# A change to a kernel

A Trainium2 kernel in raw Bass. Each change is traced through the code before it is run; then its result is given, and at the end why.

## The inputs

From the reference program:

~~~python
kernel_name = 'mk_gps_d2_gnn_r8_4cd7da'
~~~

The reference program's inputs, by name, type and shape:

~~~text
x: float32 [1024, 512]
src: int32 [33792]
dst: int32 [33792]
edge_attr_64: float32 [33792, 64]
L0_gnn_Wq: float32 [512, 512]
L0_gnn_bq: float32 [512]
L0_gnn_Wk: float32 [512, 512]
L0_gnn_bk: float32 [512]
L0_gnn_Wv: float32 [512, 512]
L0_gnn_bv: float32 [512]
L0_mix_w_qkv: float32 [512, 1536]
L0_mix_w_out: float32 [512, 512]
L0_mix_b_out: float32 [512]
L0_ffn_switch_w: float32 [16, 512]
L0_ffn_switch_b: float32 [16]
L0_ffn_expert_w: float32 [16, 512, 512]
L0_ffn_expert_b: float32 [16, 512]
L1_gnn_u: float32 [1, 16]
L1_gnn_W1: float32 [576, 1024]
L1_gnn_b1: float32 [1024]
L1_gnn_W2: float32 [1024, 512]
L1_gnn_b2: float32 [512]
L1_mix_base_centers: float32 [8, 16, 64]
L1_mix_center_deltas: float32 [8, 16, 64]
L1_mix_log_scales: float32 [8, 16]
L1_mix_log_amps: float32 [8, 16]
L1_mix_movement_scale_param: float32 [1]
L1_mix_temperature: float32 [1]
L1_mix_qkv_w: float32 [1536, 512]
L1_mix_out_w: float32 [512, 512]
L1_ffn_router_w: float32 [64, 512]
L1_ffn_w1: float32 [256, 512]
L1_ffn_b1: float32 [256]
L1_ffn_w2: float32 [512, 256]
L1_ffn_b2: float32 [512]
~~~

## The kernel

This version passes the check below. Parts that the changes do not touch are left out, as marked.

~~~python
from contextlib import ExitStack
import numpy as np
import concourse.bass as bass
from concourse import mybir
F32 = mybir.dt.float32
F32R = mybir.dt.float32r
I32 = mybir.dt.int32
BF16 = mybir.dt.bfloat16
U32 = mybir.dt.uint32
U16 = mybir.dt.uint16
I16 = mybir.dt.int16
ALU = mybir.AluOpType
ACT = mybir.ActivationFunctionType
AX = mybir.AxisListType.X
P = 128
N = 1024
D = 512
T = N // P
C = D // P
HALF = N // 2
TH = T // 2
# ... lines 22 to 24 left out
NCH = EDGES // CHUNK
# ... lines 26 to 35 left out
LOADS = 4
EDGE_RING = LOADS * 4
# ... lines 38 to 43 left out
E2 = 64
CAP2 = 512
HID = 1024
FFN = 256
HEADS = 8
PAIRS = HEADS // 2
HD = D // HEADS
# ... lines 51 to 56 left out
BIG = 3.0e38
ATT_SCALE = float(1.0 / np.sqrt(np.float32(D)))
MIX_SCALE = 1.0 / float(np.sqrt(HD)) / N
K_ID, K_TRI, K_IOTA, K_ONE = 0, 128, 256, 384
K_TOK, K_REV16, K_REV64, K_LOQ, K_LOK, K_CUP, K_CDN = 512, 520, 536, 600, 601, 602, 668
# ... lines 62 to 116 left out
    for step in routed_attention_steps():
# ... lines 118 to 137 left out
        for th in range(2):
# ... lines 139 to 146 left out
    for step in splat_steps():
# ... lines 148 to 157 left out
    for step in attention_steps():
        if step[0] in ("mT", "oU", "oT"):
# ... lines 160 to 167 left out
        elif step in LAST_BANKS:
            add(*step, bank=LAST_BANKS[step])
    return jobs
def routed_attention_steps():
    between = {(5, 1): [("xT", 1, 0), ("xT", 1, 1)], (6, 0): [("xT", 1, 2), ("xT", 1, 3)],
               (7, 0): [("lT", 0, 0)], (8, 0): [("rt0", 0)]}
    steps = []
# ... lines 175 to 183 left out
F_ORDER = [(0, 0), (1, 0), (0, 1), (1, 1)]
ROUTED = 2
# ... lines 186 to 190 left out
def splat_steps():
    steps = []
    for c in range(PAIRS + 1):
        logits = [("L", c - 1, it, jh) for it in range(T) for jh in range(2)] if c else []
# ... lines 195 to 201 left out
        for i, (job, count) in enumerate(zip(work, behind)):
            steps.append(job)
            steps += logits[:count]
            logits = logits[count:]
# ... lines 206 to 210 left out
    for step in splat_steps():
# ... lines 212 to 214 left out
        if step[0] in ("p", "V1", "mT"):
# ... lines 216 to 227 left out
def attention_steps():
    steps = []
    lag = 3
    for n in range(UNITS + lag):
        if n < UNITS:
            steps.append(("E", n))
        if n >= lag and (n - lag) % T == 0 and n >= lag + 2 * T and (n - lag) // T - 2 != 2 * PAIRS - 3:
            steps.append(("oT", (n - lag) // T - 2))
        if n >= lag:
            steps.append(("O", n - lag))
        if n == 1:
            steps.append(("mT", PAIRS - 1))
        group, place = divmod(n - lag, T)
        if group > 0 and place == 2:
            steps.append(("oU", group - 1))
        if group > 0 and place == 3:
            steps.append(("oN", group - 1))
        if group == 2 * PAIRS - 1 and place == 4:
            steps.append(("oT", group - 1))
# ... lines 247 to 262 stand in the diff
           ("W2b", 1, ("HW", 0, 1, 3)), ("Lq", 0, ("H", 1, 1, 3)), ("Lk", 1, ("HW", 1, 1, 3)),
           ("Lv", 0, ("p", "q", 3, 1)), ("Lo", 1, ("p", "k", 3, 1)), ("F", 0, ("O", 7, 1))]
ROW_LOADS = [(0, 2), (2, 8), (8, 16)]
GROUPS = [((0, 2), (2, 4), (4, 6), (6, 8)), ((0, 4), (4, 7), (7, 8)), ((0, 2), (2, 4), (4, 8)), ((0, 4), (4, 7), (7, 8))]
def build(nc, a):
    jobs = plan_jobs()
    index = {name: i for i, (name, _) in enumerate(jobs)}
    assert len(index) == len(jobs)
    bank_of = dict(jobs)
# ... lines 272 to 275 left out
    windex = {name: i for i, (name, _, _) in enumerate(WEIGHTS)}
    stage_of, place_of, loads = {}, {}, [0] * 4
    for name, _, _ in WEIGHTS:
        stage_of[name] = {"W1a": 2, "W2a": 3, "F": 0}.get(name, (loads[0] + loads[1]) % 2)
# ... lines 280 to 283 left out
    with ExitStack() as ctx:
        def sb(name, shape, dt=F32):
            return ctx.enter_context(nc.sbuf_tensor(name, shape, dt))
        def f32(ap):
            return ap[:].bitcast(F32)
        def sem(name):
            return ctx.enter_context(nc.semaphore(name))
        xn = sb("xn", [P, T, D])
        arena_at = -(-nc.sbuf_base // 32) * 32
        arena = sb("arena", [P, 4 * T * D + 6 * P])
        wraw_at = -(-nc.sbuf_base // 32) * 32
        wraw = sb("wraw", [P, 2, C * D])
        slot = [sb(f"slot{i}", [P, 2, C, D], F32R) for i in range(4)]
        xT = [sb(f"xT{i}", [P, 2, C, HALF], F32R) for i in range(2)]
# ... lines 298 to 302 left out
        rowa, rowb = rows[:, 0:D], rows[:, D:2 * D]
# ... lines 304 to 310 left out
        tri = kst[:, K_TRI:K_TRI + P]
        ones = kst[:, K_ONE:K_ONE + P]
        edges = arena[:, 0:EDGE_RING * EK * EA].rearrange("p (c k d) -> p c k d", k=EK, d=EA)
        AW = T * D
        xres = arena[:, 0:AW].rearrange("p (t d) -> p t d", t=T)
# ... lines 316 to 323 left out
        VW = T * HEADS * (HD + 1)
# ... lines 325 to 332 left out
        big6 = arena[:, AW:AW + 8 * D].rearrange("p (r t e) -> p r t e", r=8, t=T)
        csquare = gath[:, 0, :]
        flat = xn[:, :, :].rearrange("p t d -> p (t d)")
# ... lines 336 to 356 left out
        staging = [wraw[:, 0, :], wraw[:, 1, :]] + [xn[:, TH * i:TH * (i + 1), :].rearrange("p t d -> p (t d)") for i in range(2)]
# ... lines 358 to 373 left out
        mv = cols[:, 48:64].rearrange("p (t s) -> p t s", t=T)
        rstd = cols[:, 64:72]
        c_a, c_b, c_c, c_d, c_e, c_f, c_g, c_h = (cols[:, 72 + 8 * i:80 + 8 * i] for i in range(8))
# ... lines 377 to 380 left out
        bias_hl = nc.alloc_sbuf_tensor_at("bias_hl", [P, 2, 2 * C], F32R, offset=arena_at + 4 * (AW + D))
        bias_product, bias_sum = cols[:, 88:92], cols[:, 92:93]
        f1c = cols[:, 168:170]
        means = cols[:, 160:168]
        negc = cols[:, 173:174]
        sbrow = sb("sbrow", [P, EXPERTS])
# ... lines 387 to 394 stand in the diff
        rwT = dstf[:, :, :].rearrange("p c k -> p (c k)")[:, 0:C * E2].rearrange("p (c e) -> p c e", c=C)
        par = dstf[:, :, :].rearrange("p c k -> p (c k)")[:, 192:192 + 10 * PAIRS].rearrange("p (r c) -> p r c", c=PAIRS)
        mx = key[:, 8 * T:12 * T].bitcast(F32).rearrange("p (c b t) -> p c b t", c=2, b=2)
        def dram(name, shape, dt=F32):
            return nc.dram_tensor(name, shape, dt, kind="Internal").ap()
# ... lines 400 to 402 left out
        mdram = dram("row_maxima", (PAIRS, 2, 2, N))
        mm_done = sem("mm_done")
        evicted = [sem(f"evicted{b}") for b in range(8)]
        hi_done = sem("hi_done")
        w_in = [sem(f"w_in{i}") for i in range(4)]
        w_hi = sem("w_hi")
        w_split = sem("w_split")
# ... lines 410 to 437 left out
        std_ready = sem("std_ready")
        xn_ready = sem("xn_ready")
# ... lines 440 to 443 left out
        logit_ready = sem("logit_ready")
        router_hi = sem("router_hi")
        router_split = sem("router_split")
        lexp_done = sem("lexp_done")
        onehot_ready = sem("onehot_ready")
# ... lines 449 to 462 left out
        rowb_in = sem("rowb_in")
# ... lines 464 to 478 left out
        p_lo = sem("p_lo")
        p_used = sem("p_used")
        m_stored = sem("m_stored")
        m_in = sem("m_in")
        o_ready = sem("o_ready")
# ... lines 484 to 489 stand in the diff
        out_sent = sem("out_sent")
        def side_number(step):
            _, side, c, th = step
            return 4 * c + 2 * "qk".index(side) + th
        def side_step(kind, i):
            return (kind, "qk"[i // 2 % 2], i // 4, i % 2)
        def finished(eng, *name):
            eng.wait_ge(mm_done, index[name] + 1)
        def emptied(eng, *name):
            eng.wait_ge(evicted[bank_of[name]], turn_of[name] + 1)
        def group_number(layer, g):
            return sum(len(x) for x in GROUPS[:layer]) + g
        def at(*name):
            return bank[:, bank_of[name], :]
# ... lines 504 to 554 left out
        def mirror(eng, v, copy):
            for part_ in range(2):
# ... lines 557 to 561 left out
                ins.then_inc(evicted[bank_of[("GT", part_, v)]], 1)
# ... lines 563 to 578 left out
        def _(sp):
            xv = a["x"].rearrange("(t p) d -> p t d", p=P)
            for i in range(4):
                sp.dma_start(xn[:, 2 * i:2 * i + 2, :], xv[:, 2 * i:2 * i + 2, :]).then_inc(x_in[i], 16)
# ... lines 583 to 620 left out
            def load_edges(j):
                lo = EDGE_RING // LOADS * j
                hi = min(lo + EDGE_RING // LOADS, NCH)
# ... lines 624 to 650 left out
            sp.dma_start(xres, a["x"].rearrange("(t p) d -> p t d", p=P)).then_inc(xres_in, 16)
            finished(sp, "segT", 1)
            sp.dma_start(rowa, a["L0_gnn_bv"].rearrange("(a d) -> a d", a=1).to_broadcast([P, D])).then_inc(rows_in, 16)
            sp.dma_start(rowb, a["L0_mix_b_out"].rearrange("(a d) -> a d", a=1).to_broadcast([P, D])).then_inc(rows_in, 16)
# ... lines 655 to 658 left out
            def load_rows(group):
                lo, hi = ROW_LOADS[group]
                rows = f32(slot[2 + lo // 8])[0:CAPR, :, :, :].rearrange("p v c d -> p (v c) d")[:, lo % 8:lo % 8 + hi - lo, :]
                sp.dma_start(rows, xbuf[lo * CAPR:hi * CAPR].rearrange("(e p) d -> p e d", p=CAPR)).then_inc(xb_in[group], 16)
# ... lines 663 to 670 left out
            sp.dma_start(par[:, 8, 0:1], a["L1_mix_movement_scale_param"].rearrange("(a b) -> a b", a=1).to_broadcast([P, 1])).then_inc(par_in, 16)
            sp.dma_start(par[:, 8, 1:2], a["L1_mix_temperature"].rearrange("(a b) -> a b", a=1).to_broadcast([P, 1])).then_inc(par_in, 16)
            sp.wait_ge(bias_added, 1)
            sp.dma_start(rowa, a["L1_gnn_b2"].rearrange("(a d) -> a d", a=1).to_broadcast([P, D])).then_inc(rowa_in, 16)
            sp.dma_start(rowb, a["L1_ffn_b2"].rearrange("(a d) -> a d", a=1).to_broadcast([P, D])).then_inc(rowb_in, 16)
# ... lines 676 to 702 left out
            sp.wait_ge(w_split, windex["Lo"] + 1)
            sp.dma_start(rwT, a["rwT"].rearrange("(c p) e -> p c e", p=P)).then_inc(rw_in, 16)
            ov = a["out"].rearrange("(t p) d -> t p d", p=P)
            for t in range(T):
                sp.wait_ge(y_ready, t + 1)
                sp.dma_start(ov[t], xres[:, t, :]).then_inc(out_sent, 16)
            sp.wait_ge(out_sent, 16 * T)
        @blk.gpsimd
        def _(pool):
# ... lines 712 to 716 left out
            pool.dma_start(base.rearrange("p v c -> p c v"), spand.rearrange("(a c) v -> a c v", a=1).to_broadcast([P, NCH, SPANS])).then_inc(base_in, 16)
            pool.wait_ge(buf_cleared, 16)
            for t in range(T):
                pool.wait_ge(route_ready, 1 + t // TH)
                pool.wait_ge(xn_ready, T + t + 1)
                pool.indirect_dma_start(xbuf, bass.IndirectOffsetOnAxis(ap=idx[:, 0, t:t + 1], axis=0),
                                        xn[:, t, :], None).then_inc(rows_sent, 16)
            for e in range(EXPERTS):
                if e >= 4:
                    emptied(pool, "eY", e - 4)
                pool.dma_start(eb[e % 4], a["L0_ffn_expert_b"][e:e + 1].to_broadcast([CAPR, D])).then_inc(eb_in[e % 4], 16)
# ... lines 728 to 735 left out
            pool.wait_ge(xn_ready, 3 * T)
            for t in range(T):
                pool.tensor_tensor(xres[:, t, :], xres[:, t, :], xn[:, t, :], ALU.add).then_inc(rows_added, 1)
                pool.wait_ge(rows_added, 2 * t + 1)
                pool.tensor_tensor(xres[:, t, :], xres[:, t, :], rowa, ALU.add).then_inc(rows_added, 1)
            for i in range(4 * PAIRS):
                pool.wait_ge(sq_hi, i + 1)
                pool.tensor_tensor(split_sq[:, i % 4, 1], raw_sq[:, i % 4], f32(split_sq[:, i % 4, 0]), ALU.subtract).then_inc(sq_lo, 1)
            pool.wait_ge(w_split, windex["Lv"] + 1)
            pool.wait_ge(sq_lo, 4 * PAIRS)
            pool.memset(f32(lone_keys)[64:128], 0.0).then_inc(keys_zeroed, 1)
            pool.wait_ge(keys_zeroed, 1)
            for c in range(PAIRS):
                finished(pool, "L", c, T - 1, 1)
                if c >= 2:
                    finished(pool, "E", 2 * T * (c - 1) - 1)
                both = slot[3][0:64, c // 2, 2 * (c % 2):2 * (c % 2) + 2, :].rearrange("p a i -> p (a i)")
# ... lines 753 to 759 stand in the diff
        @blk.tensor
        def _(pe):
            def open_bank(*name):
                if turn_of[name]:
                    pe.wait_ge(evicted[bank_of[name]], turn_of[name])
                return at(*name)
            def close(ins):
                ins.then_inc(mm_done, 1)
            def mm3(out, L, R, start, stop, **kw):
                pe.matmul(out, L[1], R[0], start=start, stop=False, **kw)
                pe.matmul(out, L[0], R[0], start=False, stop=False, **kw)
                return pe.matmul(out, L[0], R[1], start=False, stop=stop, **kw)
            def turn_rows(layer, t):
                pe.wait_ge(xn_ready, layer * T + t + 1)
# ... lines 774 to 781 left out
            def product(name, L, R, ks=C, waits=None):
# ... lines 783 to 790 left out
            def last_router_logits():
                for th in range(2):
                    for t in range(th * TH, (th + 1) * TH):
                        turn_rows(3, t)
                    pe.wait_ge(router_split, 2)
# ... lines 796 to 828 left out
            pe.wait_ge(w_split, windex["mWk"] + 1)
# ... lines 830 to 834 left out
            pe.wait_ge(w_split, windex["mWv"] + 1)
# ... lines 836 to 842 left out
            pe.wait_ge(w_split, windex["mWo"] + 1)
# ... lines 844 to 846 left out
            pe.wait_ge(w_split, windex["mWqT"] + 1)
# ... lines 848 to 853 left out
            pe.wait_ge(w_split, windex["WqT"] + 1)
# ... lines 855 to 857 left out
            def key_weight(k):
                if k == 0:
                    pe.wait_ge(half_split, 1)
                elif k == TWO:
                    pe.wait_ge(w_split, windex["WkT"] + 1)
# ... lines 863 to 1020 left out
            for hh in range(2):
                for th in range(2):
                    pe.wait_ge(w_split, windex[("W1a", "W1b")[hh]] + 1)
# ... lines 1024 to 1036 left out
                    pe.wait_ge(w_split, windex[("W2a", "W2b")[hh]] + 1)
# ... lines 1038 to 1050 left out
            def logits(step):
# ... lines 1052 to 1069 left out
            for step in splat_steps():
                if step[0] == "p":
                    _, side, c, th = step
                    n = "qk".index(side)
                    if c == 0:
                        pe.wait_ge(w_split, windex[("Lq", "Lk")[n]] + 1)
                    product(step, lambda k: sl(n, k, c * P, c * P + P), lambda k: hl(xT[th], k))
                elif step[0] == "d2":
# ... lines 1078 to 1080 left out
                    o = open_bank(*step)
                    pe.matmul(o, onesblk[:, :], split_sq[:, i % 4, 0, 1], start=True, stop=False)
                    pe.matmul(o, onesblk[:, :], split_sq[:, i % 4, 1, 1], start=False, stop=False)
                    close(mm3(o, [at_[:, c, :] for at_ in centers], [split_sq[:, i % 4, v, 0] for v in range(2)], False, True))
                elif step[0] == "L":
                    logits(step)
                elif step[0] == "mT":
                    turn_maxima(step)
                elif step[0] == "V1":
                    if step[1] == 0:
# ... lines 1091 to 1097 stand in the diff
                if step == ("E", 1):
                    emptied(pe, "V1", 5)
                if step == ("O", 0):
                    for t in range(T):
                        emptied(pe, "V1", t)
                    pe.wait_ge(vone_set, 1)
                if step[0] == "mT":
                    turn_maxima(step)
                elif step[0] == "oU":
                    g = step[1]
                    for b in range(2):
                        emptied(pe, "O", g, b)
# ... lines 1110 to 1146 left out
                elif step[0] == "X3":
                    t = step[1]
                    if t == 0:
                        pe.wait_ge(w_split, windex["Lo"] + 1)
# ... lines 1151 to 1158 left out
                elif step[0] == "lT":
                    th = step[2]
                    pe.wait_ge(router_split, 2)
                    for t in range(th * TH, (th + 1) * TH):
                        emptied(pe, "xT", 3, t)
                    o = open_bank(*step)
                    for k in range(C):
                        ins = mm3(o[0:E2, :], hl(rwP, k), hl(xT[th], k), k == 0, k == C - 1)
                    close(ins)
                elif step[0] == "rt1":
                    o = open_bank("rt1")
                    for t in range(T):
                        if t % TH == 0:
                            emptied(pe, "lT", 1, t // TH)
                        ins = pe.transpose(o[:, t * E2:(t + 1) * E2], lT[1][:, chunk(t)], ident[0:E2, 0:E2])
                    close(ins)
                elif step[0] == "F1":
# ... lines 1176 to 1192 stand in the diff
        def used(eng, n):
            if last_of_group(n):
                finished(eng, "O", n // T, 1)
            else:
                eng.wait_ge(p_used, n // T * (T - 1) + n % T + 1)
# ... lines 1198 to 1203 left out
        def _(act):
            steps = [0]
            def link(ins):
                steps[0] += 1
                ins.then_inc(achain, 1)
                act.wait_ge(achain, steps[0])
            def split_weight(name):
                i = windex[name]
                _, s, after = WEIGHTS[i]
                act.wait_ge(w_in[stage_of[name]], 16 * (place_of[name] + (2 if name == "F" else 1)))
                if after:
                    finished(act, *after)
                act.activation(slot[s][:, 0, :, :].rearrange("p c d -> p (c d)"), staging[stage_of[name]], ACT.Copy).then_inc(w_hi, 1)
            def hi(name, **kw):
                (h, _), src = target(name)
                finished(act, *name)
                act.activation(h, src, kw.pop("func", ACT.Copy), **kw).then_inc(hi_done, 1)
            def deviation(layer, g):
                w = slice(*GROUPS[layer][g])
                act.wait_ge(var_ready, group_number(layer, g) + 1)
                act.activation(rstd[:, w], rstd[:, w], ACT.Sqrt).then_inc(std_ready, 1)
# ... lines 1225 to 1251 left out
            act.wait_ge(w_in[stage_of["WkT"]], 16 * (place_of["WkT"] + 1))
            raw = staging[stage_of["WkT"]].rearrange("p (c d) -> p c d", c=C)
            act.activation(slot[2][:, 0, 0:TWO, :], raw[:, 0:TWO], ACT.Copy).then_inc(half_hi, 1)
            act.activation(slot[2][:, 0, TWO:C, :], raw[:, TWO:C], ACT.Copy).then_inc(w_hi, 1)
            def copy_edges(r, ring):
                act.activation(ecopy[:, r, :, 0:EA], edges[:, ring], ACT.Copy).then_inc(edges_copied, 1)
            emptied(act, "R")
            def middle(i, name):
# ... lines 1260 to 1269 left out
                elif name[0] == "S":
                    _, it, jh = name
                    if (it, jh) == (0, 0):
                        split_weight("Wv")
                        act.wait_ge(small_in, 80)
                        act.activation(swP[:, 0], swT[:, :, :], ACT.Copy).then_inc(router_hi, 1)
                    finished(act, *name)
                    act.activation(scores[:, it, jh * HALF:(jh + 1) * HALF], at(*name), ACT.Identity,
                                   bias=rcol[:, it:it + 1], scale=ATT_SCALE).then_inc(evicted[bank_of[name]], 1)
# ... lines 1279 to 1300 left out
            def exponentials(t):
                act.wait_ge(masked, t + 1)
                act.activation(scores[:, t, :], scores[:, t, :], ACT.Exp, bias=c_a[:, t:t + 1],
                               accum_out=c_b[:, t:t + 1]).then_inc(exp_done, 1)
# ... lines 1305 to 1328 left out
            act.wait_ge(logit_ready, 1)
            act.activation(tail[:, 1], tail[:, 1], ACT.Exp).then_inc(lexp_done, 1)
            act.wait_ge(par_in, 64)
            act.activation(par[:, 2:4, :], par[:, 0:2, :], ACT.Exp).then_inc(par_exp, 1)
            act.activation(par[:, 9, 0:1], par[:, 8, 0:1], ACT.Exp, scale=-1.0).then_inc(par_exp, 1)
            def expert_high(e, half):
# ... lines 1335 to 1339 left out
                act.activation(slot[e % 2][:, 0, part_, :], ering[:, e % WRING, part_, :], ACT.Copy).then_inc(ew_hi, 1)
# ... lines 1341 to 1345 left out
            for e in range(EXPERTS):
# ... lines 1347 to 1349 left out
                act.activation(xbT[e % 2][:, 0], at("eT", e)[:, 0:C * CAPR].rearrange("p (c s) -> p c s", c=C), ACT.Copy).then_inc(xb_hi, 1)
# ... lines 1351 to 1377 left out
            for step in splat_steps():
                if step[0] == "p":
# ... lines 1380 to 1387 left out
                    act.activation(raw_sq[:, i % 4, 1], at(*step), ACT.Square).then_inc(evicted[bank_of[step]], 1)
                    emptied(act, *step)
                    act.activation(split_sq[:, i % 4, 0], raw_sq[:, i % 4], ACT.Copy).then_inc(sq_hi, 1)
                    if step == ("p", "q", PAIRS - 1, 1):
                        split_weight("Lv")
                elif step[0] == "d2":
# ... lines 1394 to 1400 left out
                    w = pring[:, i % 4, 0:HALF]
                    act.activation(w, at(*step), ACT.Exp,
                                   bias=par[:, 5, c:c + 1], scale=par[:, 4, c:c + 1]).then_inc(evicted[bank_of[step]], 1)
                    emptied(act, *step)
                    if side == "q":
                        link(act.activation(w, w, ACT.Identity, scale=par[:, 6, c:c + 1]))
                    act.activation(pring[:, i % 4, HALF:2 * HALF].bitcast(F32R), w, ACT.Copy).then_inc(wh_ready, 1)
                elif step[0] == "V1":
                    hi(step)
            def p_high(n):
                emptied(act, "E", n)
                if n >= 3:
                    used(act, n - 3)
# ... lines 1414 to 1419 stand in the diff
                    n = step[1]
                    finished(act, *step)
                    if n >= 3:
                        act.wait_ge(p_lo, n - 2)
                    b = bank_of[step]
                    act.activation(pexp[:, n % 3], bank[:, b:b + 2, :], ACT.Exp).then_inc(evicted[b], 1)
# ... lines 1426 to 1429 left out
                if step[0] == "O" and last_of_group(step[1]):
# ... lines 1431 to 1433 left out
                    for b in range(2):
                        finished(act, "O", g, b)
                        act.activation(otmp[:, b, :], bank[0:HD + 1, 6 + b, :], ACT.Copy).then_inc(evicted[6 + b], 1)
                if step[0] == "oT":
                    hi(step)
                if step == ("E", 3 * UNITS // 4):
                    split_weight("Lo")
                if step == ("oT", 2 * PAIRS - 1):
                    split_weight("F")
# ... lines 1443 to 1461 stand in the diff
                    act.activation(xn[:, 2 * f + th, :], at(*step), ACT.Gelu, bias=f1c[:, f:f + 1]).then_inc(evicted[bank_of[step]], 1)
                    emptied(act, *step)
                    act.activation(slot[2][:, 0, 2 * f + th, :], xn[:, 2 * f + th, :], ACT.Copy).then_inc(f_hi, 1)
        @blk.vector
        def _(dve):
            steps = [0]
            def link(ins):
                steps[0] += 1
                ins.then_inc(chain, 1)
                dve.wait_ge(chain, steps[0])
            def split_weight(name):
                i = windex[name]
                s = WEIGHTS[i][1]
                dve.wait_ge(w_hi, i + 1)
                flat = slot[s][:, :, :, :].rearrange("p v c d -> p v (c d)")
                dve.tensor_tensor(flat[:, 1], staging[stage_of[name]], f32(flat[:, 0]), ALU.subtract).then_inc(w_split, 1)
            def lo(name, bias=None, op=ALU.add):
# ... lines 1479 to 1484 left out
                ins.then_inc(evicted[bank_of[name]], 1)
# ... lines 1486 to 1488 left out
            def variance(layer, g):
                w = slice(*GROUPS[layer][g])
                dve.tensor_scalar(rstd[:, w], mv[:, w, 1], EPS, None, ALU.add).then_inc(var_ready, 1)
            def normalise(layer, g, src):
                w = slice(*GROUPS[layer][g])
                dve.wait_ge(std_ready, group_number(layer, g) + 1)
                link(dve.reciprocal(rstd[:, w], rstd[:, w]))
                for t in range(*GROUPS[layer][g]):
                    dve.tensor_scalar(xn[:, t, :], src(t), mv[:, t, 0:1], rstd[:, t:t + 1], ALU.subtract, ALU.mult).then_inc(xn_ready, 1)
# ... lines 1498 to 1515 left out
            dve.tensor_reduce(ends[:, 2:3], far, AX, ALU.max).then_inc(ends_ready, 1)
            dve.scalar_tensor_tensor(key[:, :], dsti, float(N), srci, ALU.mult, ALU.add).then_inc(keys_ready, 1)
# ... lines 1518 to 1561 left out
            ins.then_inc(evicted[bank_of[("VK",)]], 1)
# ... lines 1563 to 1715 left out
            for t in range(T):
                finished(dve, "XB", t)
                dve.tensor_tensor(xres[:, t, :], at("XB", t), xres[:, t, :], ALU.add).then_inc(evicted[bank_of[("XB", t)]], 1)
            for t in range(T - 4, T):
                emptied(dve, "XB", t)
            L, X, OH, Y, Z = (tail[:, i] for i in range(5))
            def over_e(ap, e):
                return ap.unsqueeze(2).to_broadcast([P, ap.shape[1], e])
            def over_t(lo_, e, tiles=T):
                return kst[:, lo_:lo_ + e].unsqueeze(1).to_broadcast([P, tiles, e])
            def by_tile(name):
                return at(*name)[:, 0:TH * EXPERTS].rearrange("p (t e) -> p t e", t=TH)
            def choose(th):
# ... lines 1729 to 1731 left out
                dve.tensor_tensor(L[:, w], by_tile(name), sbrow[:, :].unsqueeze(1).to_broadcast([P, TH, EXPERTS]),
                                  ALU.add).then_inc(evicted[bank_of[name]], 1)
# ... lines 1734 to 1736 left out
                if th:
                    ins.then_inc(logit_ready, 1)
# ... lines 1739 to 1741 left out
                dve.tensor_tensor(OH[:, w], Y[:, w], over_e(c_b[:, w], EXPERTS), ALU.is_equal).then_inc(onehot_ready, 1)
            def place(th):
                w = slice(th * TH, (th + 1) * TH)
                tot, cum = ("tot0", th), ("cum0", th)
                finished(dve, *cum)
                finished(dve, *tot)
                dve.wait_ge(onehot_ready, th + 1)
# ... lines 1749 to 1755 left out
                ins.then_inc(evicted[bank_of[tot]], 1)
                emptied(dve, *tot)
                dve.tensor_tensor(Z[:, w], by_tile(cum), Z[:, w], ALU.add).then_inc(evicted[bank_of[cum]], 1)
# ... lines 1759 to 1768 left out
                dve.tensor_tensor(idx[:, 0, w], c_d[:, w], c_e[:, w], ALU.add).then_inc(route_ready, 1)
            for step in routed_attention_steps():
# ... lines 1771 to 1777 left out
                elif step[0] == "AV":
# ... lines 1779 to 1782 left out
                    dve.scalar_tensor_tensor(xres[:, s, :], at("AV", s), c_d[:, s:s + 1], xres[:, s, :], ALU.mult, ALU.add).then_inc(evicted[bank_of[("AV", s)]], 1)
# ... lines 1784 to 1791 left out
                elif step[0] == "xT":
                    if step[2] == T - 1:
                        normalise(1, 2, lambda t: xres[:, t, :])
# ... lines 1795 to 1799 left out
            place(1)
            dve.tensor_copy(idx[:, 1, :], c_g).then_inc(route_ready, 1)
            dve.wait_ge(lexp_done, 1)
            link(dve.tensor_reduce(c_c, X, AX, ALU.add))
            link(dve.reciprocal(c_c, c_c))
# ... lines 1805 to 1819 stand in the diff
                dve.tensor_tensor(slot[e % 2][:, 1, part_, :], ering[:, e % WRING, part_, :], f32(slot[e % 2][:, 0, part_, :]),
                                  ALU.subtract).then_inc(ew_split, 1)
            def rows_low(e):
                dve.wait_ge(xb_hi, e + 1)
                dve.tensor_tensor(xbT[e % 2][:, 1], at("eT", e)[:, 0:C * CAPR].rearrange("p (c s) -> p c s", c=C), f32(xbT[e % 2][:, 0]),
                                  ALU.subtract).then_inc(evicted[bank_of[("eT", e)]], 1)
# ... lines 1826 to 1828 left out
            for t in range(T):
                dve.scalar_tensor_tensor(xres[:, t, :], xn[:, t, :], c_e[:, t:t + 1], xres[:, t, :], ALU.mult, ALU.add).then_inc(res_ready, 1)
# ... lines 1831 to 1846 left out
            for e in range(EXPERTS + 1):
# ... lines 1848 to 1853 left out
                if e > 0:
# ... lines 1855 to 1859 left out
                    dve.tensor_tensor(ey[y % Y_RING], at("eY", y)[0:CAPR, :], eb[y % 4], ALU.add).then_inc(evicted[bank_of[("eY", y)]], 1)
            split_weight("W1a")
            split_weight("W2a")
            for g in range(2):
                finished(dve, "aggT", g)
                dve.tensor_copy(aggT[0:EA, g * HALF:(g + 1) * HALF], at("aggT", g)[0:EA, :]).then_inc(evicted[bank_of[("aggT", g)]], 1)
# ... lines 1866 to 1868 left out
            def routed(t):
                dve.wait_ge(gathered[t], 16)
                dve.scalar_tensor_tensor(xres[:, t, :], gath[:, t, :], c_d[:, t:t + 1], xres[:, t, :], ALU.mult, ALU.add).then_inc(res_ready, 1)
# ... lines 1872 to 1894 left out
            for hh in range(2):
                for th in range(2):
# ... lines 1897 to 1905 left out
                    for t in range(TH):
# ... lines 1907 to 1913 left out
                        dve.tensor_tensor(xres[:, s, :], at(*name), xres[:, s, :], ALU.add).then_inc(evicted[bank_of[name]], 1)
                    if hh == 0 and th == 0:
# ... lines 1916 to 1923 left out
                        flat = cblk.rearrange("p c r -> p (c r)")
                        link(dve.tensor_tensor(csquare, flat, flat, ALU.mult))
                        link(dve.tensor_copy(centers[0][:, :, :], cblk))
                        dve.tensor_tensor(centers[1][:, :, :], cblk, f32(centers[0]), ALU.subtract).then_inc(blk_ready, 1)
# ... lines 1928 to 1931 left out
            dve.scalar_tensor_tensor(par[:, 5, :], at("csq")[:, 0:PAIRS], 0.25, par[:, 4, :], ALU.mult, ALU.mult).then_inc(evicted[bank_of[("csq",)]], 1)
# ... lines 1933 to 1942 left out
            def maxima(step):
# ... lines 1944 to 1949 left out
                dve.scalar_tensor_tensor(mneg[1], o, -1.0, f32(mneg[0]), ALU.mult, ALU.subtract).then_inc(evicted[0], 1)
            for step in vector_order():
# ... lines 1952 to 1955 left out
                elif step[0] == "L":
# ... lines 1957 to 1959 left out
                    dve.tensor_reduce(mxh[:, c % 2, jh, :, it:it + 1], bank[:, b:b + 2, :], AX, ALU.max).then_inc(evicted[b], 1)
# ... lines 1961 to 1973 left out
            def normalise_head(g, b):
# ... lines 1975 to 1977 left out
                r = c_a[:, b * TH:(b + 1) * TH]
                link(dve.reciprocal(r.unsqueeze(2), o[:, :, HD:HD + 1]))
                h = 2 * c + b
                ins = dve.tensor_tensor(xn[:, ih * TH:(ih + 1) * TH, h * HD:(h + 1) * HD], o[:, :, 0:HD],
                                        r.unsqueeze(2).to_broadcast([P, TH, HD]), ALU.mult)
                if b == 0:
                    link(ins)
                else:
                    ins.then_inc(evicted[0], 1)
# ... lines 1987 to 2014 stand in the diff
                    used(dve, n - 3)
                if n == 0:
                    finished(dve, "V1", T - 1)
                dve.tensor_copy(psplit(n % 3, 0)[:, 0, :], pexp[:, n % 3, 0, :]).then_inc(p_hi[0], 1)
            def p_low(n):
                dve.wait_ge(p_hi[0], n + 1)
                dve.wait_ge(p_hi[1], n + 1)
                dve.tensor_tensor(psplit(n % 3, 1), pexp[:, n % 3], f32(psplit(n % 3, 0)), ALU.subtract).then_inc(p_lo, 1)
            for step in attention_steps():
                if step[0] == "mT":
                    maxima(step)
                elif step[0] in ("oU", "oN"):
                    normalise_head(step[1], int(step[0] == "oN"))
                elif step[0] == "oT":
                    lo(step)
# ... lines 2030 to 2040 stand in the diff
                        p_low(step[1] - 1)
                    if step[1] == UNITS - 1:
# ... lines 2043 to 2081 stand in the diff
SHAPES = [("x", (N, D), F32), ("src_chunks", (P, IDS), I32), ("dst_chunks", (P, IDS), I32),
          ("dst_rows", (NCH, CHUNK), I32), ("edge_attr_64", (EDGES, EA), F32),
          ("L0_gnn_Wv", (D, D), F32), ("bq_col", (P, C), F32), ("bk_col", (P, C), F32), ("L0_gnn_bv", (D,), F32),
          ("L0_mix_w_qkv", (D, 3 * D), F32), ("L0_mix_w_out", (D, D), F32), ("L0_mix_b_out", (D,), F32),
          ("L0_ffn_switch_b", (EXPERTS,), F32), ("L0_ffn_expert_b", (EXPERTS, D), F32),
          ("L1_gnn_W1", (D + EA, HID), F32), ("L1_gnn_b1", (HID,), F32), ("L1_gnn_W2", (HID, D), F32),
# ... lines 2088 to 2091 left out
          ("rwT", (D, E2), F32), ("w1T", (D, FFN), F32), ("w2T", (FFN, D), F32),
          ("splat_par", (P, 2, PAIRS), F32), ("splat_ctr", (P, 2, PAIRS, SPLATS), F32)]
# ... lines 2094 to 2134 left out
~~~

## The check

Each version is built for the chip and then run in the instruction-level simulator with its race detector on. The run must end, and the outputs must be finite and agree with the reference within bounds. A version can fail by a data race, a semaphore race, a deadlock, NaN or inf, wrong values, a read of memory that it has not written, or a refusal by the build. The simulator fills memory that was never written with NaN and refuses most reads of bytes that still belong to an earlier tile.

## Change 1, to the kernel above

~~~diff
--- before.py
+++ after.py
@@ -247,16 +247,16 @@
         if n == UNITS + lag - 2:
             steps.append(("oT", 2 * PAIRS - 3))
     return steps + [("X3", 0), ("oU", 2 * PAIRS - 1), ("oN", 2 * PAIRS - 1), ("X3", 1), ("X3", 2), ("oT", 2 * PAIRS - 1)] + [
-        ("X3", t) for t in range(3, T - 1)] + last_steps()
+        ("X3", t) for t in range(3, T - 2)] + last_steps()
 def last_steps():
-    steps = [("xT", 3, t) for t in range(TH)] + [("X3", T - 1)]
-    steps += [("xT", 3, t) for t in range(TH, T - 1)] + [("lT", 1, 0), ("xT", 3, T - 1), ("F1", 0, 0), ("lT", 1, 1), ("rt1",)]
-    steps += [("F1", 1, 0), ("F1", 0, 1), ("F1", 1, 1)] + [("F2", t) for t in range(4)] + [("cum1",), ("tot1",)]
-    return steps + [("F2", t) for t in range(4, T)]
-LAST_BANKS = {("xT", 3, 0): 6, ("xT", 3, 1): 7, ("xT", 3, 2): 0, ("xT", 3, 3): 1, ("xT", 3, 4): 6, ("xT", 3, 5): 7,
-              ("xT", 3, 6): 0, ("lT", 1, 0): 1, ("xT", 3, 7): 2, ("F1", 0, 0): 3, ("lT", 1, 1): 4, ("rt1",): 6,
-              ("F1", 1, 0): 7, ("F1", 0, 1): 0, ("F1", 1, 1): 1, ("F2", 0): 2, ("F2", 1): 3, ("F2", 2): 4, ("F2", 3): 5,
-              ("cum1",): 6, ("tot1",): 7, ("F2", 4): 0, ("F2", 5): 1, ("F2", 6): 6, ("F2", 7): 7}
+    steps = [("xT", 3, 0), ("xT", 3, 1), ("X3", T - 2), ("xT", 3, 2), ("xT", 3, 3), ("X3", T - 1), ("lT", 1, 0)]
+    steps += [("xT", 3, t) for t in range(TH, T)] + [("F1", 0, 0), ("lT", 1, 1), ("F1", 1, 0), ("rt1",)]
+    steps += [("F1", 0, 1), ("F1", 1, 1)] + [("F2", t) for t in range(2)] + [("cum1",)]
+    return steps + [("F2", t) for t in range(2, T)]
+LAST_BANKS = {("xT", 3, 0): 6, ("xT", 3, 1): 7, ("xT", 3, 2): 0, ("xT", 3, 3): 1, ("lT", 1, 0): 2, ("xT", 3, 4): 3,
+              ("xT", 3, 5): 6, ("xT", 3, 6): 7, ("xT", 3, 7): 0, ("F1", 0, 0): 1, ("lT", 1, 1): 4, ("F1", 1, 0): 2,
+              ("rt1",): 3, ("F1", 0, 1): 5, ("F1", 1, 1): 6, ("F2", 0): 7, ("F2", 1): 0, ("cum1",): 2, ("F2", 2): 1,
+              ("F2", 3): 4, ("F2", 4): 5, ("F2", 5): 6, ("F2", 6): 3, ("F2", 7): 7}
 WEIGHTS = [("mWk", 1, None), ("mWv", 3, None), ("mWo", 1, ("GK", 0)), ("mWqT", 3, ("VK",)),
            ("WqT", 0, ("M", 3)), ("WkT", 2, ("B", 3)), ("Wv", 3, ("Q", 3, 1)),
            ("W1a", 0, ("eY", EXPERTS - 2)), ("W2a", 1, ("eY", EXPERTS - 1)), ("W1b", 0, ("H", 0, 1, 3)),
@@ -387,8 +387,17 @@
         swT = sb("swT", [P, C, EXPERTS])
         swP = sb("swP", [P, 2, C, EXPERTS], F32R)
         mneg = [key[0:2 * T, 12 * T:12 * T + P].bitcast(F32R), swP[0:2 * T].rearrange("p v c e -> p (v c e)")]
-        b2_fr = slot[1][:, 0, 0, :]
-        one_fr = slot[1][:, 0, 1, 0:P]
+        b2_rows = nc.alloc_sbuf_tensor_at("b2_rows", [P, D + P], F32R, offset=arena_at + 4 * (AW + 2 * VW + 8 * HALF))
+        b2_fr = b2_rows[:, 0:D]
+        one_fr = b2_rows[:, D:D + P]
+        top8 = big6[:, 0, :, 0:8]
+        where8 = big6[:, 0, :, 8:16].bitcast(U32)
+        picked = big6[:, 0, :, 16:18]
+        logits2 = big6[:, 1]
+        hot_first, hot_second, hot_both, hot_coded, hot_kept = (
+            arena[:, AW + 3 * D + i * D // 2:AW + 3 * D + (i + 1) * D // 2].bitcast(BF16) for i in range(5))
+        tri16, one16 = (arena[:, AW + 6 * D + i * P // 2:AW + 6 * D + (i + 1) * P // 2].bitcast(BF16) for i in range(2))
+        exp_dump = big6[:, 7]
         rwP = slot[3][:, :, :, 0:E2]
         lT = [wraw[0:(EXPERTS, E2)[n], 1, 0:N] for n in range(2)]
         lone_keys = nc.alloc_sbuf_tensor_at("lone_keys", [P, 2, N], F32R, offset=wraw_at + 4 * C * D)
@@ -484,6 +493,11 @@
         gelu_done = sem("gelu_done")
         f_hi = sem("f_hi")
         f_ready = sem("f_ready")
+        f_late = sem("f_ready_second_half")
+        b2_filled = sem("b2_filled")
+        b2_copied = sem("b2_copied")
+        router_consts = sem("router_consts")
+        scale_ready = sem("scale_ready")
         b2_split = sem("b2_split")
         rw_in = sem("rw_in")
         y_ready = sem("y_ready")
@@ -753,7 +767,20 @@
                 pool.tensor_copy(lone_keys[0:64, c % 2, :], both.bitcast(F32)).then_inc(keys_copied, 1)
                 pool.wait_ge(keys_copied, c + 1)
                 pool.memset(both.bitcast(F32), 0.0).then_inc(keys_alone, 1)
-            for n, (f, th) in enumerate(F_ORDER):
+            pool.wait_ge(rowb_in, 16)
+            pool.memset(f32(one_fr), 1.0).then_inc(b2_filled, 1)
+            pool.memset(f32(b2_fr), 0.0).then_inc(b2_filled, 1)
+            pool.wait_ge(b2_filled, 2)
+            pool.tensor_copy(b2_fr[0:1, :], rowb[0:1, :]).then_inc(b2_copied, 1)
+            pool.tensor_copy(b2_fr[32:33, :], rowb[32:33, :]).then_inc(b2_copied, 1)
+            pool.wait_ge(b2_copied, 2)
+            pool.tensor_tensor(b2_fr[32:33, :], rowb[32:33, :], f32(b2_fr[32:33, :]), ALU.subtract).then_inc(b2_split, 1)
+            pool.wait_ge(b2_split, 1)
+            finished(pool, "O", 2 * PAIRS - 1, 1)
+            pool.tensor_copy(tri16, tri).then_inc(router_consts, 1)
+            pool.tensor_copy(one16, ones).then_inc(router_consts, 1)
+            pool.wait_ge(router_consts, 2)
+            for n, (f, th) in enumerate(F_ORDER[:2]):
                 i = 2 * f + th
                 pool.wait_ge(f_hi, n + 1)
                 pool.tensor_tensor(slot[2][:, 1, i, :], xn[:, i, :], f32(slot[2][:, 0, i, :]), ALU.subtract).then_inc(f_ready, 1)
@@ -1091,7 +1118,6 @@
                         pe.wait_ge(w_split, windex["Lv"] + 1)
                     product(step, lambda k: xt(step[1], k), lambda k: sl(0, k))
             fw = slot[0][:, :, :, :].rearrange("p v c d -> p v (c d)")
-            ohs = big6[:, 4].rearrange("p t e -> p (t e)")
             for step in attention_steps():
                 if step[0] in ("E", "oU", "oT"):
                     open_bank(*step)
@@ -1176,17 +1202,24 @@
                     _, f, th = step
                     pe.wait_ge(w_split, windex["F"] + 1)
                     product(step, lambda k: hl(fw, slice(k * FFN + f * P, k * FFN + f * P + P)), lambda k: hl(xT[th], k))
-                elif step[0] in ("cum1", "tot1"):
+                elif step[0] == "cum1":
+                    pe.wait_ge(router_consts, 2)
                     pe.wait_ge(onehot_ready, ROUTED + 1)
-                    close(pe.matmul(open_bank(*step), tri if step[0] == "cum1" else ones, ohs, start=True, stop=True))
+                    o = open_bank(*step)
+                    pe.matmul(o, tri16, hot_both, start=True, stop=False)
+                    for s in range(1, T):
+                        ins = pe.matmul(o[:, s * E2:T * E2], one16, hot_both[:, 0:(T - s) * E2], start=False, stop=s == T - 1)
+                    close(ins)
                 elif step[0] == "F2":
                     t = step[1]
                     pe.wait_ge(b2_split, 1)
                     o = open_bank(*step)
                     pe.matmul(o, one_fr, b2_fr, start=True, stop=False)
                     for k in range(2):
-                        if t % TH == 0:
-                            pe.wait_ge(f_ready, F_ORDER.index((k, t // TH)) + 1)
+                        if t == 0:
+                            pe.wait_ge(f_ready, k + 1)
+                        elif t == TH:
+                            pe.wait_ge(f_late, k + 1)
                         ins = mm3(o, hl(slot[2], 2 * k + t // TH, chunk(t % TH)), hl(fw, slice(C * FFN + k * D, C * FFN + (k + 1) * D)),
                                   False, k == 1)
                     close(ins)
@@ -1414,6 +1447,11 @@
                 if n == 0:
                     finished(act, "V1", T - 1)
                 act.activation(psplit(n % 3, 0)[:, 1, :], pexp[:, n % 3, 1, :], ACT.Copy).then_inc(p_hi[1], 1)
+            def normalised(g):
+                act.wait_ge(scale_ready, g + 1)
+                for t in range(*GROUPS[3][g]):
+                    act.activation(xn[:, t, :], xres[:, t, :], ACT.Identity, bias=c_h[:, t:t + 1],
+                                   scale=rstd[:, t:t + 1]).then_inc(xn_ready, 1)
             act.wait_ge(st_ready, 4 * PAIRS)
             for step in attention_steps():
                 if step[0] == "E":
@@ -1443,19 +1481,26 @@
                     act.wait_ge(rw_in, 16)
                     act.activation(rwP[:, 0], rwT, ACT.Copy).then_inc(router_hi, 1)
                     deviation(3, 0)
+                    normalised(0)
+                if step == ("X3", T - 1):
+                    normalised(1)
+                    deviation(3, 2)
+                    normalised(2)
                 if step[0] == "xT":
-                    if step[2] == T - 2:
-                        deviation(3, 2)
-                    hi(step)
                     if step[2] == TH - 1:
                         deviation(3, 1)
+                    hi(step)
                 if step[0] == "lT":
                     th = step[2]
                     finished(act, *step)
                     act.activation(lT[1][:, th * HALF:(th + 1) * HALF], at(*step)[0:E2, :], ACT.Copy).then_inc(evicted[bank_of[step]], 1)
                 if step == ("rt1",):
+                    finished(act, "rt1")
+                    act.activation(logits2, at("rt1").rearrange("p (t e) -> p t e", t=T), ACT.Copy).then_inc(evicted[bank_of[("rt1",)]], 1)
                     act.wait_ge(logit_ready, 2)
-                    act.activation(big6[:, 1], big6[:, 1], ACT.Exp).then_inc(lexp_done, 1)
+                    for t in range(T):
+                        act.activation(exp_dump[:, t], logits2[:, t], ACT.Exp, bias=c_a[:, t:t + 1], accum_out=c_c[:, t:t + 1])
+                    act.activation(c_e, c_b, ACT.Exp).then_inc(lexp_done, 1)
                 if step[0] == "F1":
                     _, f, th = step
                     finished(act, *step)
@@ -1805,15 +1850,6 @@
             dve.wait_ge(route_ready, 3)
             link(dve.tensor_tensor(c_d, c_f, c_c, ALU.mult))
             link(dve.tensor_tensor(c_e, c_h, c_c, ALU.mult))
-            def before(Z, tot, cum, n):
-                for t in range(1, T):
-                    ins = dve.tensor_tensor(Z[:, t, :], tot[:, t - 1, :], Z[:, t - 1, :], ALU.add)
-                    if t < T - 1:
-                        link(ins)
-                ins.then_inc(evicted[bank_of[("tot" + n,)]], 1)
-                emptied(dve, "tot" + n)
-                dve.tensor_tensor(Z, cum, Z, ALU.add).then_inc(evicted[bank_of[("cum" + n,)]], 1)
-                emptied(dve, "cum" + n)
             def expert_low(e, half):
                 part_ = slice(2 * half, 2 * half + 2)
                 dve.wait_ge(ew_hi, 2 * e + half + 1)
@@ -1987,28 +2023,30 @@
                     emptied(dve, "oU", g)
                     dve.sem_inc(o_ready, 1)
             def attention_out(t):
-                if t == T - 1:
-                    normalise(3, 1, lambda t: xres[:, t, :])
                 finished(dve, "X3", t)
                 dve.tensor_tensor(xres[:, t, :], at("X3", t), xres[:, t, :], ALU.add).then_inc(evicted[bank_of[("X3", t)]], 1)
                 emptied(dve, "X3", t)
                 link(moments(t, xres[:, t, :]))
                 if t in (3, 6, 7):
                     variance(3, (3, 6, 7).index(t))
-                if t == 4:
-                    normalise(3, 0, lambda t: xres[:, t, :])
-                    split_weight("F")
-                if t == 5:
-                    dve.wait_ge(router_hi, 2)
-                    dve.tensor_tensor(rwP[:, 1], rwT, f32(rwP[:, 0]), ALU.subtract).then_inc(router_split, 1)
-            def last_bias():
-                dve.wait_ge(rowb_in, 16)
-                finished(dve, "X3", T - 1)
-                link(dve.memset(f32(one_fr), 1.0))
-                link(dve.memset(f32(b2_fr), 0.0))
-                link(dve.tensor_copy(b2_fr[0:1, :], rowb[0:1, :]))
-                link(dve.tensor_copy(b2_fr[32:33, :], rowb[32:33, :]))
-                dve.tensor_tensor(b2_fr[32:33, :], rowb[32:33, :], f32(b2_fr[32:33, :]), ALU.subtract).then_inc(b2_split, 1)
+                if t == 3:
+                    scales(0)
+                if t in (4, 5):
+                    flat = slot[0][:, :, :, :].rearrange("p v c d -> p v (c d)")
+                    w = slice((t - 4) * 2 * D, (t - 3) * 2 * D)
+                    dve.wait_ge(w_hi, windex["F"] + 1)
+                    ins = dve.tensor_tensor(flat[:, 1, w], staging[stage_of["F"]][:, w], f32(flat[:, 0, w]), ALU.subtract)
+                    if t == 5:
+                        ins.then_inc(w_split, 1)
+                        dve.wait_ge(router_hi, 2)
+                        dve.tensor_tensor(rwP[:, 1], rwT, f32(rwP[:, 0]), ALU.subtract).then_inc(router_split, 1)
+                if t == T - 1:
+                    scales(2)
+            def scales(g):
+                w = slice(*GROUPS[3][g])
+                dve.wait_ge(std_ready, group_number(3, g) + 1)
+                link(dve.reciprocal(rstd[:, w], rstd[:, w]))
+                dve.scalar_tensor_tensor(c_h[:, w], mv[:, w, 0], -1.0, rstd[:, w], ALU.mult, ALU.mult).then_inc(scale_ready, 1)
             def p_high(n):
                 emptied(dve, "E", n)
                 if n >= 3:
@@ -2030,11 +2068,9 @@
                 elif step[0] == "X3":
                     attention_out(step[1])
                 elif step[0] == "xT":
-                    if step[2] == T - 1:
-                        normalise(3, 2, lambda t: xres[:, t, :])
+                    if step[2] == TH - 1:
+                        scales(1)
                     lo(step)
-                    if step[2] == T - 1:
-                        last_bias()
                 if step[0] == "E":
                     p_high(step[1])
                     if step[1] >= 1:
@@ -2043,39 +2079,39 @@
                         p_low(UNITS - 1)
                 if step == ("E", 3 * UNITS // 4):
                     split_weight("Lo")
-            L, X, O1, O2, OS, Y, Z, W = (big6[:, i] for i in range(8))
-            finished(dve, "rt1")
-            dve.tensor_copy(L, at("rt1").rearrange("p (t e) -> p t e", t=T)).then_inc(evicted[bank_of[("rt1",)]], 1)
+            def by_expert(hot):
+                return hot.rearrange("p (t e) -> p t e", t=T)
             emptied(dve, "rt1")
-            link(dve.tensor_reduce(c_a, L, AX, ALU.max))
-            dve.tensor_tensor(X, L, over_e(c_a, E2), ALU.subtract).then_inc(logit_ready, 1)
-            def first_of(oh, logits, greatest):
-                link(dve.tensor_tensor(oh, logits, over_e(greatest, E2), ALU.is_equal))
-                link(dve.tensor_tensor(Y, oh, over_t(K_REV64, E2), ALU.mult))
-                link(dve.tensor_reduce(c_b, Y, AX, ALU.max))
-                link(dve.tensor_tensor(oh, Y, over_e(c_b, E2), ALU.is_equal))
-            first_of(O1, L, c_a)
-            link(dve.scalar_tensor_tensor(W.rearrange("p t e -> p (t e)"), O1.rearrange("p t e -> p (t e)"), -BIG,
-                                          L.rearrange("p t e -> p (t e)"), ALU.mult, ALU.add))
-            link(dve.tensor_reduce(c_c, W, AX, ALU.max))
-            first_of(O2, W, c_c)
-            dve.tensor_tensor(OS, O1, O2, ALU.add).then_inc(onehot_ready, 1)
+            for t in range(T):
+                ins = dve.max(top8[:, t, :], logits2[:, t, :])
+            link(ins)
+            link(dve.tensor_scalar(c_a.unsqueeze(2), top8[:, :, 0:1], -1.0, None, ALU.mult))
+            dve.tensor_tensor(c_b.unsqueeze(2), top8[:, :, 1:2], top8[:, :, 0:1], ALU.subtract).then_inc(logit_ready, 1)
+            for t in range(T):
+                ins = dve.max_index(where8[:, t, :], top8[:, t, :], logits2[:, t, :])
+            link(ins)
+            link(dve.tensor_scalar(picked, where8[:, :, 0:2], -1.0, float(E2), ALU.mult, ALU.add))
+            for k, hot in enumerate((hot_first, hot_second)):
+                link(dve.tensor_tensor(by_expert(hot), over_t(K_REV64, E2), picked[:, :, k:k + 1].to_broadcast([P, T, E2]), ALU.is_equal))
+            dve.tensor_tensor(hot_both, hot_first, hot_second, ALU.add).then_inc(onehot_ready, 1)
+            dve.wait_ge(onehot_ready, ROUTED + 1)
+            link(dve.tensor_tensor(hot_coded, hot_both, hot_second, ALU.add))
             dve.wait_ge(lexp_done, 2)
-            link(dve.tensor_reduce(c_d, X, AX, ALU.add))
-            link(dve.reciprocal(c_d, c_d))
-            link(dve.tensor_tensor(Y, X, O2, ALU.mult))
-            link(dve.tensor_reduce(c_e, Y, AX, ALU.add))
-            link(dve.tensor_tensor(c_e, c_e, c_d, ALU.mult))
+            link(dve.reciprocal(c_c, c_c))
+            for n, (f, th) in enumerate(F_ORDER):
+                if th:
+                    i = 2 * f + th
+                    dve.wait_ge(f_hi, n + 1)
+                    dve.tensor_tensor(slot[2][:, 1, i, :], xn[:, i, :], f32(slot[2][:, 0, i, :]), ALU.subtract).then_inc(f_late, 1)
             finished(dve, "cum1")
-            finished(dve, "tot1")
-            link(dve.memset(Z[:, 0, :], 0.0))
-            before(Z, at("tot1").rearrange("p (t e) -> p t e", t=T), at("cum1").rearrange("p (t e) -> p t e", t=T), "1")
-            for oh, prob in ((O1, c_d), (O2, c_e)):
-                link(dve.tensor_tensor(Y, Z, oh, ALU.mult))
-                link(dve.tensor_reduce(c_f, Y, AX, ALU.add))
-                link(dve.tensor_scalar(c_f, c_f, float(CAP2), None, ALU.is_lt))
-                link(dve.tensor_tensor(prob, prob, c_f, ALU.mult))
-            link(dve.tensor_tensor(c_d, c_d, c_e, ALU.add))
+            dve.scalar_tensor_tensor(hot_kept, at("cum1"), float(CAP2), hot_coded, ALU.is_lt, ALU.mult).then_inc(evicted[bank_of[("cum1",)]], 1)
+            emptied(dve, "cum1")
+            link(dve.tensor_reduce(c_f, by_expert(hot_kept), AX, ALU.add))
+            link(dve.tensor_scalar(c_g, c_f, 1.5, None, ALU.is_ge))
+            link(dve.scalar_tensor_tensor(c_f, c_g, -2.0, c_f, ALU.mult, ALU.add))
+            link(dve.tensor_tensor(c_e, c_g, c_e, ALU.mult))
+            link(dve.tensor_tensor(c_d, c_f, c_e, ALU.add))
+            link(dve.tensor_tensor(c_d, c_d, c_c, ALU.mult))
             for t in range(T):
                 finished(dve, "F2", t)
                 dve.scalar_tensor_tensor(xres[:, t, :], at("F2", t), c_d[:, t:t + 1], xres[:, t, :], ALU.mult, ALU.add).then_inc(y_ready, 1)
~~~

### Trace

1. The diff, hunk by hunk.
- `last_steps` / `LAST_BANKS`: new order of X3, xT, lT, F1, rt1, F2 and cum1; `tot1` removed; new banks.
- Allocations: `b2_rows` at the end of `arena`; bf16 views `hot_*`, `tri16`, `one16`; `top8`, `where8`, `picked`, `logits2`, `exp_dump` inside `big6`.
- Semaphores: `f_late`, `b2_filled`, `b2_copied`, `router_consts`, `scale_ready`.
- Pool: builds the bias rows and router constants; does only `F_ORDER[:2]`.
- PE: `cum1` becomes eight bf16 matmuls; F2 waits on `f_ready` or `f_late`.
- ACT: `normalised(g)`; copies `rt1`; eight Exp with `accum_out`, plus one.
- DVE: `before`, `last_bias` and the layer-3 `normalise` go; `scales`, `max`/`max_index`, half of the f residuals and the `cum1` evaluation come in.

2. Do the new arena views fit? AW = 8*512 = 4096 and VW = 8*8*65 = 4160. `b2_rows` starts at word 4096+8320+4096 = 16512 and has 640 words, so it ends at 17152. The arena has 4*4096+768 = 17152. It ends exactly at the edge. `hot_*` cover AW+1536 to AW+2816, `tri16`/`one16` AW+3072 to AW+3200, and `exp_dump` AW+3584 to AW+4096. These are disjoint from each other and from `top8`/`where8`/`picked` (row 0) and `logits2` (row 1). Who used the last 640 words before is in left-out lines and stays open.

3. Is `tri16` written over live V data? V appears to lie in AW to AW+2*VW. Pool first executes `finished(pool, "O", 2 * PAIRS - 1, 1)`, after the last O product. PE waits `router_consts` 2 before reading. Closed.

4. Are the bias rows complete before F2? Memsets give `b2_filled` 2, copies `b2_copied` 2, then the subtract gives `b2_split` 1. Each dependent Pool step has its wait. The F32R copy in row 0 plus the residual in row 32, against a ones operand, gives the bias. Start partitions are 0 and 32. Closed.

5. Does the normalisation chain turn in a circle? DVE at X3 6 issues variance 1. ACT reaches `("xT",3,3)` and runs `deviation(3,1)`; DVE at the same step runs `scales(1)`. PE products xT 3,2 and 3,3 need only group 0 (tiles 0 to 3). ACT at `("X3", 7)` runs `normalised(1)`, then `deviation(3,2)` after DVE's variance 2, and DVE's `scales(2)` answers with `scale_ready` 3. `xn_ready` gains 4, 3 and 1, which keeps `3*T + t + 1` valid. ACT runs group 0 at `("oT", 2 * PAIRS - 1)`; on the printed lines no cycle appears.

6. Is the router arithmetic the same? `hot_coded` is 1 for the first choice and 2 for the second. The kept sum is 0 to 3; `c_g` = sum >= 1.5; sum - 2*c_g is the first-kept flag. The result is (first + second*exp(l2-l1))/sum of exps, as before. In `cum1`, tile t receives the triangular product plus, for s = 1 to 7, ones times tile t-s; for t = 7 these are tiles 6 down to 0, which matches the old running totals. The counts are small integers summed in fp32 PSUM. The first matmul covers all 512 columns with start, so the later ones add. Closed.

7. Do `f_ready` and `f_late` match? Pool handles (0,0) and (1,0), for `f_ready` 1 and 2. DVE handles n = 2, 3, waits `f_hi` 3 and 4, and gives `f_late` 1 and 2. F2 0 waits on `f_ready`, F2 4 on `f_late`. DVE does these before `finished(dve, "cum1")`, and ACT has passed rt1 by then because DVE waits for `lexp_done` 2 first; ACT can raise it, since `logit_ready` 2 comes earlier on DVE. Closed.

8. Do the banks of the last steps all get emptied? Listed by bank:
- 0: xT 2, xT 7, F2 1.
- 1: xT 3, F1(0,0), F2 2.
- 2: lT 0, F1(1,0), cum1.
- 3: xT 4, rt1, F2 6.
- 4: X3 6, lT 1, F2 3.
- 5: X3 7, F1(0,1), F2 4.
- 6: xT 0, xT 5, F1(1,1), F2 5.
- 7: xT 1, xT 6, F2 0, F2 7.

Bank 7 holds two F2 results; every other bank has its F2 as last user. In the old table the F2 banks were 2, 3, 4, 5, 0, 1, 6, 7, all different, so no F2 had a successor.

9. Who tells PE that F2 0 has left bank 7? `open_bank` does `pe.wait_ge(evicted[bank_of[name]], turn_of[name])`. `emptied` waits for `turn_of[name] + 1`, so a job's turn is the number of earlier jobs in its bank, each contributing one increment. For F2 7, turn = turn(F2 0) + 1. Let F2 0 have turn k; F2 7 then needs `evicted[7]` >= k+1.
The only reader of F2 results is the final DVE loop: `dve.scalar_tensor_tensor(xres[:, t, :], at("F2", t), ...).then_inc(y_ready, 1)`. It raises `y_ready`, not `evicted[7]`. The xT 6 eviction by `lo` brings the count to k, and no later job in bank 7 raises it.

10. Could another instruction supply the missing increment? The hunk ends with that loop, and the next lines are `SHAPES`, so nothing follows it on DVE. ACT's last cases are xT, lT, rt1 and F1, whose evictions go to their own banks. `cum1` raises `evicted[2]`. In its last loop SP waits only `y_ready`. The code computing `turn_of` is left out, but the two helpers fix its meaning. Earlier paired-bank jobs such as E and L raise only `evicted[b]` for their named bank, so they leave no surplus for 7; the O jobs raise `evicted[6 + b]` once each.

11. The end of the run, engine by engine. PE issues F2 0 to F2 6 and stops at the wait for F2 7. DVE drains t = 0 to 6, bringing `y_ready` to 7, then waits in `finished(dve, "F2", 7)`. SP stores tiles 0 to 6 and waits for `y_ready` 8. Nobody can move. The missing increment does not depend on timing.

12. Could something else be met sooner? ACT's eight Exp write distinct `exp_dump` and `c_c` places, and the later `c_e` Exp carries `lexp_done`; the engine queue is strict FIFO as the Trainium skill's PSUM page states, though issue order alone is not claimed as data visibility. DVE's eight `max` calls signal only on the last in the same way. These are possible concerns, not certain ones. The former owner of the `b2_rows` bytes is also unseen.

13. Weighing: the bank 7 reuse without an `evicted` increment is certain on every schedule; the step 12 concerns are only possible. The forecast is a hang at PE's opening of F2 7.

Verdict before the run: it deadlocks (chance of passing: 4 in 100).

### Result

The version deadlocked.

~~~text
DeadlockException: Deadlock detected!
simulate(): machine quiescent with 20 timeline(s) still parked — deadlock:
  The program has branches, so an instruction said to be still to come may never run.
  Core 0: PE is stuck at I-5606 (Matmult, kernel.py:1217): evicted7 (Sem108) is 41 and must be >= 42. Everything found on this core that adds to it has run; DVE I-10855 (TensorTensor, kernel.py:1527) is the last in program order.
  Core 0: ACT is stuck at I-10934 (EventSemaphore, just after kernel.py:1509): barrier_Pool_Activ
~~~

## Trying a fix

Step 9 found this: PE's `evicted7` at 41, needing 42, is F2 7 waiting for F2 0, whose reader raises only `y_ready`. The setting line is `("F2", 7): 7`. F2 7 needs a bank whose last user is evicted; bank 2 qualifies, since `cum1` raises `evicted[2]`.

~~~diff
--- before.py
+++ after.py
@@ -257,5 +257,5 @@
               ("xT", 3, 5): 6, ("xT", 3, 6): 7, ("xT", 3, 7): 0, ("F1", 0, 0): 1, ("lT", 1, 1): 4, ("F1", 1, 0): 2,
               ("rt1",): 3, ("F1", 0, 1): 5, ("F1", 1, 1): 6, ("F2", 0): 7, ("F2", 1): 0, ("cum1",): 2, ("F2", 2): 1,
-              ("F2", 3): 4, ("F2", 4): 5, ("F2", 5): 6, ("F2", 6): 3, ("F2", 7): 7}
+              ("F2", 3): 4, ("F2", 4): 5, ("F2", 5): 6, ("F2", 6): 3, ("F2", 7): 2}
 WEIGHTS = [("mWk", 1, None), ("mWv", 3, None), ("mWo", 1, ("GK", 0)), ("mWqT", 3, ("VK",)),
            ("WqT", 0, ("M", 3)), ("WkT", 2, ("B", 3)), ("Wv", 3, ("Q", 3, 1)),
~~~

F2 0 to F2 7 now take banks 7, 0, 1, 4, 5, 6, 3, 2, all different. F2 7 waits for the eviction of `cum1`, which DVE performs before the final loop and without needing F2 7, so no cycle arises. The last result and the final comparison were hidden by the hang; left-out constants such as those at `K_REV64` could still give wrong values. That risk looks small. Chance of passing: 88 in 100.

The patched version passed the check.

The run confirms the move of F2 7 to bank 2, and with it that the last store and the final comparison hold; a chip was not tried. The patch cures the fault: the reader of `("cum1",)` raises the awaited semaphore in the program itself. F2 7 now waits for that eviction, which DVE performs before its final loop anyway. No part of the change is given up. The guess about constants near `K_REV64` rested on left-out lines.

## Why change 1 failed

The rule is in `open_bank`: a job may start only when every earlier job of its bank has raised that bank's `evicted` semaphore. Before the change each of the eight F2 jobs was the last job of its own bank, with `cum1` and `tot1` placed ahead of F2 6 and F2 7, so no job followed an F2, and their reader needed to raise only `y_ready`. A chip would hang too, since the wait cannot be satisfied and the Trainium skill's page on hangs lists such waits as a cause.

The trace in hindsight. The forecast was right, and steps 9 to 11 decided it. Step 8 is false where it says "every other bank has its F2 as last user": bank 2 ended with `cum1` and held no F2, which is the place the repair uses. Steps 2, 9 and 10 touched left-out lines (the former owner of the `b2_rows` bytes, the computation of `turn_of`), and step 3 took the V location as apparent. The message bears out the turn count. The patched version keeps the `b2_rows` placement and the unsignalled Exp and `max` calls of step 12, so the check accepts them; what a chip does with them was not run.

To carry over. When a bank table is reordered, list the jobs of each bank in issue order and check that for every job with a successor that bank's `evicted` semaphore is raised once, after the job's last read; a job whose readers signal only another semaphore must be the bank's last, unless the wait of its successor is changed too.
